# A change to a kernel

A Trainium2 kernel in Tile for eight cores. Each change is traced through the code before it is run; then its result is given, and at the end why.

## The inputs

From the reference program:

~~~python
kernel_name = 'mk_adaln_d2_jaxref_r8_0a9a56'
~~~

The reference program's inputs, by name, type and shape, before any split over the cores:

~~~text
L0_attn_x: bfloat16 [4, 512, 128]
L0_attn_Wqkv: bfloat16 [384, 128]
L0_attn_Wout: bfloat16 [128, 128]
L0_attn_bout: bfloat16 [128]
L0_ffn_rms_w: bfloat16 [128]
L0_ffn_gate_w: bfloat16 [8, 128]
L0_ffn_W1: bfloat16 [8, 128, 512]
L0_ffn_b1: bfloat16 [8, 512]
L0_ffn_W2: bfloat16 [8, 512, 128]
L0_ffn_b2: bfloat16 [8, 128]
L0_c: bfloat16 [4, 128]
L0_wmod: bfloat16 [128, 768]
L1_attn_past_states: bfloat16 [2, 1, 256, 128]
L1_attn_Wq: bfloat16 [128, 128]
L1_attn_bq: bfloat16 [128]
L1_attn_Wk: bfloat16 [128, 128]
L1_attn_bk: bfloat16 [128]
L1_attn_Wv: bfloat16 [128, 128]
L1_attn_bv: bfloat16 [128]
L1_attn_Wo: bfloat16 [128, 128]
L1_attn_bo: bfloat16 [128]
L1_attn_Wrq: bfloat16 [128, 128]
L1_attn_brq: bfloat16 [128]
L1_attn_Wrk: bfloat16 [128, 128]
L1_attn_brk: bfloat16 [128]
L1_attn_Wrv: bfloat16 [128, 128]
L1_attn_brv: bfloat16 [128]
L1_attn_Wg: bfloat16 [256, 128]
L1_attn_bg: bfloat16 [128]
L1_ffn_Wg: bfloat16 [128, 8]
L1_ffn_W1: bfloat16 [8, 128, 512]
L1_ffn_W3: bfloat16 [8, 128, 512]
L1_ffn_W2: bfloat16 [8, 512, 128]
L1_c: bfloat16 [4, 128]
L1_wmod: bfloat16 [128, 768]
~~~

## The kernel

This version passes the check below. Parts that the changes do not touch are left out, as marked.

~~~python
import contextlib
import numpy as np
import concourse.bass as bass
import concourse.tile as tile
from concourse import mybir
from concourse.libnrt import (
    PhysicalAddress,
    get_dma_mask_from_physical,
    logical_to_physical_core_id,
)
F32 = mybir.dt.float32
BF = mybir.dt.bfloat16
FH = mybir.dt.float16
ALU = mybir.AluOpType
ACTF = mybir.ActivationFunctionType
AX = mybir.AxisListType
SCALE = 8.0 ** -0.5
NEG = -1.0e30
def input_shard_spec():
    b = ("core_a", "core_b")
    return {
        "L0_attn_x": (b, None, None),
        "L0_c": (b, None),
        "L1_c": (b, None),
    }
def _tables():
    cols = {}
    parts = []
    off = 0
    def add(name, a):
        nonlocal off
        a = np.asarray(a, np.float32)
        cols[name] = (off, a.shape[1])
        parts.append(a)
        off += a.shape[1]
    p = np.arange(128)
    r = p % 32
    add("ident", np.eye(128))
# ... lines 39 to 53 stand in the diff
def kernel(tc, ins, outs):
    nc = tc.nc
    out = outs[0]
    V, S, G, T = nc.vector, nc.scalar, nc.gpsimd, nc.tensor
    common, cols, percore = _tables()
    groups = [list(range(8))]
    NCOM = common.shape[1]
    com_d = nc.inline_tensor(common, name="com_tab")
    per_d = nc.inline_tensor(percore, name="per_tab")
    pid = nc.partition_id()
    par = pid % 2
    st = contextlib.ExitStack()
# ... lines 66 to 72 stand in the diff
        def big():
            return pbig.tile([128, 2, 512], F32, name="big")
# ... lines 75 to 169 stand in the diff
            r = sp.tile([128, n], F32, name=f"r{n}{nm}")
            G.tensor_tensor(r[:], v[:], mh[:, 0:n], ALU.pow)
            return r
        def stats(aps, nm):
            n = len(aps)
            bs = sp.tile([128, n, 6], F32, name=f"bs{n}{nm}")
            mv = sp.tile([128, n, 2], F32, name=f"mv{n}{nm}")
            for i, a in enumerate(aps):
                V.bn_stats(bs[:, i], a)
                V.bn_aggr(mv[:, i], bs[:, i])
            return mv
        def lnorm(dst_list, aps, nm):
            mv = stats(aps, nm)
            r = rstd(mv[:, :, 1], len(aps), 1e-5, nm)
            for i, a in enumerate(aps):
# ... lines 185 to 190 stand in the diff
            sc = sp.tile([128, 1], F32, name="sc")
            hc = sp.tile([128, 1], F32, name="hc")
            V.tensor_scalar(hc[:], ct[:], 0.5, None, ALU.mult)
            V.scalar_tensor_tensor(sc[:], sg[:], 1.0, hc[:], ALU.add, ALU.mult)
            s3 = wp.tile([128, 3], BF, name="s3" + nm)
            rs = sp.tile([128, 1], F32, name="rs_")
            V.tensor_copy(s3[:, 0:1], sc[:])
            V.tensor_tensor(rs[:], sc[:], s3[:, 0:1], ALU.subtract)
            V.tensor_copy(s3[:, 1:2], rs[:])
            V.tensor_tensor(s3[:, 2:3], rs[:], s3[:, 1:2], ALU.subtract)
            ps = misc()
            for s in range(6):
                for k in range(3):
                    T.matmul(ps[:, s:s + 1], wm[:, s * 128:(s + 1) * 128], s3[:, k:k + 1], start=(k == 0), stop=(k == 2))
            mt = wp.tile([128, 6], F32, name="mt" + nm)
            V.tensor_copy(mt[:], ps[:, 0:6])
            V.tensor_scalar(mt[:, 1:2], mt[:, 1:2], 1.0, None, ALU.add)
            V.tensor_scalar(mt[:, 4:5], mt[:, 4:5], 1.0, None, ALU.add)
            mr = wp.tile([128, 4, 128], F32, name="mr" + nm)
            ps = misc()
            for k in range(3):
                T.matmul(ps[:, 0:512], s3[:, k:k + 1].to_broadcast([128, 128]), wm[:, 256:768], start=(k == 0), stop=(k == 2))
            S.activation(mr[:].rearrange("p s d -> p (s d)"), ps[:], ACTF.Copy)
            V.tensor_scalar(mr[:, 2], mr[:, 2], 1.0, None, ALU.add)
            def clampg(g, n):
                a = sp.tile([128, n], F32, name=f"cga{n}")
                b = sp.tile([128, n], F32, name=f"cgb{n}")
                V.tensor_scalar(b[:], g, -0.25, None, ALU.min)
                V.scalar_tensor_tensor(a[:], g, 0.25, b[:], ALU.max, ALU.subtract)
                V.scalar_tensor_tensor(a[:], g, 0.0, a[:], ALU.is_ge, ALU.mult)
                V.tensor_tensor(g, a[:], b[:], ALU.add)
            clampg(mr[:, 0], 128)
            clampg(mr[:, 3], 128)
            clampg(mt[:, 2:3], 1)
            return mt, mr
        mt0, mr0 = mods(c0, wmod0, "0")
        def replicate(name, src, eng):
            t = wp.tile([128, 4, 4, 32], BF, name=name)
            G.memset(t[:, :, :, 24:32], 0.0)
# ... lines 230 to 236 stand in the diff
            return ps[:, 0:n]
        wq0 = replicate("wq0", trps(wqkv[:, 0]), acopy)
        wk0 = replicate("wk0", trps(wqkv[:, 1]), acopy)
        wv0 = wp.tile([128, 128], BF, name="wv0")
        acopy(wv0[:], trps(wqkv[:, 2]))
        woutT = wp.tile([128, 128], F32, name="woutT")
        acopy(woutT[:], trps(wout[:]))
        gwT = wp.tile([128, 8], F32, name="gwT")
        acopy(gwT[:], trps(gatew[:], 8))
        gcopy = lambda o, i: G.tensor_copy(o, i)
        wrk1 = replicate("wrk1", wl["Wrk"][:], gcopy)
        wk1 = replicate("wk1", wl["Wk"][:], gcopy)
        wq1 = replicate("wq1", wl["Wq"][:], gcopy)
        wrq1 = replicate("wrq1", wl["Wrq"][:], gcopy)
        wo1 = wp.tile([128, 128], F32, name="wo1")
# ... lines 252 to 259 stand in the diff
            S.activation(tv, ps, ACTF.Identity, bias=aug[:, p:p + 1])
            V.scalar_tensor_tensor(dst, tv, sgk[:, p:p + 1], ps, ALU.mult, ALU.add)
        def vsplit(va, kb, n, ps):
            v = ps.rearrange("p (k h e) -> p k h e", k=n, h=16)
            for k in range(n):
                S.activation(va[:, kb + k, :, 0:8], v[:, k], ACTF.Copy)
                V.tensor_tensor(va[:, kb + k, :, 8:16], v[:, k], va[:, kb + k, :, 0:8], ALU.subtract)
        def qsplit(ps):
            t = sp.tile([128, 512], FH, name="qst")
            S.activation(t[:], ps, ACTF.Copy)
# ... lines 270 to 276 stand in the diff
            for hp in range(8):
                g, j0 = hp // 2, 2 * (hp % 2)
                b = big()
                if causal:
                    for i in range(2):
                        T.matmul(b[:, i, W - 256:W], idb[:], mqb[:], start=True, stop=False)
# ... lines 283 to 291 stand in the diff
                    for k in (g - 1, g):
# ... lines 293 to 299 stand in the diff
                V.tensor_tensor(t1[:, p].rearrange("p l h e -> p h l e"), o[:, :, 0:16].rearrange("p h (l e) -> p h l e", l=2),
                                rc[:].unsqueeze(2).unsqueeze(3).to_broadcast([128, 16, 2, 8]), ALU.mult)
            if P == 1:
                ot = po.tile([128, 512], F32, name="o")
                o = ot[:, 0:272].rearrange("p (h e) -> p h e", h=16)
                if causal:
                    slots = [1, 0] if blk == 0 else [3, 2, 1, 0]
                else:
                    slots = [0, 1, 2, 3]
                ns = len(slots)
# ... lines 310 to 325 stand in the diff
                    for i in range(2):
                        for s, kb in enumerate(slots):
                            T.matmul(o[:, 2 * hp + i], pt[:, i, s], va[:, kb, 2 * hp + i], start=(s == 0), stop=(s == ns - 1))
                    yield
                norm(o, 0)
            else:
                for p in range(2):
                    ot = po.tile([128, 512], F32, name="o")
                    o = ot[:, 0:272].rearrange("p (h e) -> p h e", h=16)
                    for un in range(4):
                        g0, j0 = 2 * (un // 2), 2 * (un % 2)
                        b = big()
                        for gg in range(2):
# ... lines 339 to 348 stand in the diff
                                h = 4 * (g0 + gg) + j0 + i
                                for s in range(2):
                                    T.matmul(o[:, h], pt[:, i, 2 * gg + s], va[:, 2 * p + s, h], start=(s == 0), stop=(s == 1))
                        yield
# ... lines 353 to 359 stand in the diff
            yield
        tp = misc()
        for i in range(4):
            T.transpose(tp[:, i * 128:(i + 1) * 128], zf[:, i], idf)
        hf = wp.tile([128, 512], F32, name="hf")
        hTs = wp.tile([128, 2, 512], FH, name="hTs")
        V.tensor_scalar(hf[:], tp[:], mt0[:, 1:2], mt0[:, 0:1], ALU.mult, ALU.add)
        acopy(hTs[:, 0], hf[:])
        V.tensor_tensor(hTs[:, 1], hf[:], hTs[:, 0], ALU.subtract)
        hq = wp.tile([128, 2, 2, 128], FH, name="hq")
        for l in range(2):
            V.tensor_copy(hq[:, l], hTs[:, l].rearrange("p (b a c) -> p c b a", c=2, b=2)[:, bass.ds(par, 1)].rearrange("p c b a -> p (c b) a"))
        def keys(ks, w, srcs, aug_half):
            for gg in range(2):
                for off, parts, n in srcs:
                    b = big()
                    for i in range(2):
                        g = 2 * gg + i
                        for k, a in enumerate(parts):
                            T.matmul(b[:, i, 0:n], w[:, g].rearrange("p j z -> p (j z)"), a, start=(k == 0), stop=(k == len(parts) - 1))
                    if aug_half:
                        for p in range(2):
# ... lines 382 to 387 stand in the diff
                for k, a in enumerate(pl):
# ... lines 389 to 400 stand in the diff
        V.tensor_tensor(gab[:], mr0[:, 0], bout_bc[:], ALU.mult)
        for blk in range(2):
            V.tensor_tensor(xb[:, blk], xo[:, blk], gab[:], ALU.add)
        rmsf = wp.tile([128, 1], F32, name="rmsf")
        V.tensor_copy(rmsf[:], rmsw[:])
        ksr = wp.tile([128, 4, 512], FH, name="ksr")
        prep = {}
        def prep_gen():
            prep["m1"] = mods(c1, wmod1, "1")
            yield
            tp = misc(BF)
            for i in range(4):
                T.transpose(tp[:, i * 128:(i + 1) * 128], past[:, i], idb[:])
            pT = wp.tile([128, 512], BF, name="pT")
            acopy(pT[:], tp[:, 0:512])
# ... lines 416 to 421 stand in the diff
                V.tensor_copy(bf[:, i:i + 1], bl[n][:])
            bop = wp.tile([128, 1], F32, name="bop")
            ps = misc()
            T.matmul(ps[:, 0:1], wl["Wo"][:], bl["bv"][:], start=True, stop=True)
            V.tensor_tensor(bop[:], ps[:, 0:1], bf[:, 1:2], ALU.add)
            bgh = wp.tile([128, 1], F32, name="bgh")
            V.tensor_scalar(bgh[:], bf[:, 3:4], 0.5, None, ALU.mult)
            prep["bop"], prep["bgh"], prep["brv"] = bop, bgh, bf[:, 2:3]
            yield
        x1 = wp.tile([128, 2, 128], F32, name="x1")
        x2 = wp.tile([128, 2, 128], F32, name="x2")
        x3 = wp.tile([128, 2, 128], F32, name="x3")
        def bc_mask(m8):
            b = big()
            bv = b[:].rearrange("p a (e q) -> p (a e) q", e=4)
            for e in range(8):
                T.matmul(bv[:, e], m8[:, e:e + 1].to_broadcast([128, 128]), idh[:], start=True, stop=True)
            return bv
# ... lines 440 to 445 left out
            V.max_index(i8[:], v8[:], lg[:])
            i8f = sp.tile([128, 8], F32, name="i8f")
            V.tensor_copy(i8f[:], i8[:])
            return lg, v8, i8f
        def exchange(blk):
            for arm in tc.SwitchCoreId([mybir.EngineType.Pool], n=512):
                lg = arm.logical
                peer = lg - lg % 8 + ((lg % 8) ^ 1)
                pd = logical_to_physical_core_id(peer, arm.node_id_4, trn_type="TRN2")
                ps_ = logical_to_physical_core_id(lg, arm.node_id_4, trn_type="TRN2")
                pa = PhysicalAddress.from_phys(pd)
                mask = get_dma_mask_from_physical(ps_, pd)
                cc.remote_dma(hTp[:, blk], hT1[:, blk], remote_sem=sem_x[blk], pid=pa.pnc, routing_id=pa.rid, dma_engine_mask=mask)
        def layer0_block(blk):
            ps = misc()
            for g in range(4):
                for l in range(2):
                    T.matmul(ps[:, g * 128:(g + 1) * 128], wq0[:, g].rearrange("p j z -> p (j z)"), hq[:, l, blk], start=(l == 0), stop=(l == 1))
# ... lines 464 to 470 stand in the diff
            T.matmul(ps[:, 0:128], ct[:], woutT[:], start=True, stop=True)
            yield
            t = sp.tile([128, 128], F32, name="t0")
            V.tensor_tensor(t[:], ps[:, 0:128], mr0[:, 0], ALU.mult)
            V.tensor_tensor(x1[:, blk], t[:], xb[:, blk], ALU.add)
            z = sp.tile([128, 128], F32, name="z")
            lnorm([z[:]], [x1[:, blk]], "b")
            yield
            V.tensor_tensor(z[:], z[:], mr0[:, 2], ALU.mult)
            V.tensor_tensor(z[:], z[:], mr0[:, 1], ALU.add)
            mv = stats([z[:]], "c")
            ms = sp.tile([128, 1], F32, name="ms")
            V.scalar_tensor_tensor(ms[:], mv[:, 0, 0:1], mv[:, 0, 0:1], mv[:, 0, 1:2], ALU.mult, ALU.add)
            r = rstd(ms[:], 1, 1e-6, "c")
            yield
            zh = sp.tile([128, 128], F32, name="zh")
            V.tensor_scalar(zh[:], z[:], r[:], None, ALU.mult)
            tp = misc()
            T.transpose(tp[:, 0:128], zh[:], idf)
            xn = sp.tile([128, 128], F32, name="xn")
            S.activation(xn[:], tp[:, 0:128], ACTF.Copy, scale=rmsf[:])
            yield
            xs = sp.tile([128, 2, 128], FH, name="xs")
            V.tensor_copy(xs[:, 0], xn[:])
            V.tensor_tensor(xs[:, 1], xn[:], xs[:, 0], ALU.subtract)
            ps = misc()
            T.matmul(ps[:, 0:8], xn[:], gwT[:], start=True, stop=True)
            lg, v8, i8f = top8(ps[:, 0:8])
            yield
            nm = sp.tile([128, 1], F32, name="nm")
            V.tensor_scalar(nm[:], v8[:, 0:1], -1.0, None, ALU.mult)
            ex = sp.tile([128, 8], F32, name="ex")
            se = sp.tile([128, 1], F32, name="se")
            S.activation(ex[:], lg[:], ACTF.Exp, bias=nm[:], accum_out=se[:])
            rs = sp.tile([128, 1], F32, name="rs")
            V.reciprocal(rs[:], se[:])
            mp = mpad[blk]
            V.tensor_scalar(mp[:, 0:8], iota8, i8f[:, 0:1], None, ALU.is_equal)
            mw = sp.tile([128, 8], F32, name="mw")
            V.tensor_scalar(mw[:], mp[:, 0:8], rs[:], 0.5, ALU.mult, ALU.mult)
            mb = bc_mask(mp[:, 0:8])
            mbs = sp.tile([128, 8, 128], FH, name="mbs")
            acopy(mbs[:], mb)
            ps = misc()
            T.matmul(ps[:, 0:128], mp[:], idh[:], start=True, stop=True)
            mT = sp.tile([128, 128], FH, name="mT")
            acopy(mT[:], ps[:, 0:128])
            yield
            xm = sp.tile([128, 2, 8, 128], FH, name="xm")
            for l in range(2):
                V.tensor_tensor(xm[:, l], mbs[:], xs[:, l].unsqueeze(1).to_broadcast([128, 8, 128]), ALU.mult)
            hp = misc()
# ... lines 523 to 530 stand in the diff
            hsf = sp.tile([128, 512], F32, name="hsf")
            V.scalar_tensor_tensor(hsf[:], th[:], 1.0, hp[:], ALU.add, ALU.mult)
            hs = sp.tile([128, 2, 4, 128], FH, name="hs")
            hsv = hs[:].rearrange("p l c q -> p l (c q)")
            acopy(hsv[:, 0], hsf[:])
            V.tensor_tensor(hsv[:, 1], hsf[:], hsv[:, 0], ALU.subtract)
            yield
            b = big()
            for g in range(2):
                T.matmul(b[:, g], e0[:], b2x[:, 512 * g:512 * g + 512], start=True, stop=False)
                for l in range(2):
                    for fc in range(4):
                        T.matmul(b[:, g].rearrange("p (e d) -> p e d", e=4), hs[:, l, fc], w2[:, 4 * g:4 * g + 4, fc], start=False, stop=(l == 1 and fc == 3))
# ... lines 544 to 552 stand in the diff
            yield
            z1 = sp.tile([128, 128], F32, name="z")
            lnorm([z1[:]], [x2[:, blk]], "d")
            tp = misc()
# ... lines 557 to 562 stand in the diff
            exchange(blk)
            yield
        def run(*gens):
            live = list(gens)
            while live:
                for g in list(live):
                    try:
                        next(g)
                    except StopIteration:
                        live.remove(g)
        def skew(n, g):
# ... lines 574 to 587 stand in the diff
        yo = wp.tile([128, 2, 128], BF, name="yo")
        def qproj(w, parts, bi):
            ps = misc()
            for g in range(4):
                for k, a in enumerate(parts):
                    T.matmul(ps[:, g * 128:(g + 1) * 128], w[:, g].rearrange("p j z -> p (j z)"), a, start=(k == 0), stop=False)
                T.matmul(ps[:, g * 128:(g + 1) * 128], biasq[:, bi, g * 128:(g + 1) * 128], e0[:], start=False, stop=True)
            return qsplit(ps[:])
        def layer1_block(blk):
# ... lines 597 to 603 stand in the diff
            T.matmul(ps[:, 0:128], wo1[:], ct[:], start=True, stop=True)
            yield
            oT = sp.tile([128, 128], F32, name="oT")
            V.tensor_scalar(oT[:], ps[:, 0:128], bop[:], None, ALU.add)
            os_ = sp.tile([128, 2, 128], FH, name="os")
            V.tensor_copy(os_[:, 0], oT[:])
            V.tensor_tensor(os_[:, 1], oT[:], os_[:, 0], ALU.subtract)
# ... lines 611 to 617 stand in the diff
            V.tensor_copy(rTh[:], rT[:])
            ps = misc()
            for l in range(2):
                T.matmul(ps[:, 0:128], wg2[:, 0], os_[:, l], start=(l == 0), stop=False)
            T.matmul(ps[:, 0:128], wg2[:, 1], rTh[:], start=False, stop=True)
            tg = sp.tile([128, 128], F32, name="tg")
            S.activation(tg[:], ps[:, 0:128], ACTF.Tanh, scale=0.5, bias=bgh[:])
            yield
            df = sp.tile([128, 128], F32, name="df")
            V.tensor_tensor(df[:], rT[:], oT[:], ALU.subtract)
            V.scalar_tensor_tensor(df[:], tg[:], 1.0, df[:], ALU.add, ALU.mult)
            V.scalar_tensor_tensor(df[:], df[:], 0.5, oT[:], ALU.mult, ALU.add)
            mx = sp.tile([128, 128], F32, name="mx")
            V.tensor_scalar(mx[:], df[:], mt1[:, 2:3], None, ALU.mult)
            tp = misc()
            T.transpose(tp[:, 0:128], mx[:], idf)
            yield
            V.tensor_tensor(x3[:, blk], x2[:, blk], tp[:, 0:128], ALU.add)
            z = sp.tile([128, 128], F32, name="z")
            lnorm([z[:]], [x3[:, blk]], "e")
            tp = misc()
            T.transpose(tp[:, 0:128], z[:], idf)
            yield
            xf3 = sp.tile([128, 128], F32, name="xn")
            V.tensor_scalar(xf3[:], tp[:, 0:128], mt1[:, 4:5], mt1[:, 3:4], ALU.mult, ALU.add)
            xn = sp.tile([128, 128], FH, name="xn3")
            acopy(xn[:], xf3[:])
            ps = misc()
            T.matmul(ps[:, 0:8], xf3[:], wgt[:], start=True, stop=True)
            lg, v8, i8f = top8(ps[:, 0:8])
            yield
            dd = sp.tile([128, 1], F32, name="dd")
            V.tensor_tensor(dd[:], v8[:, 0:1], v8[:, 1:2], ALU.subtract)
            th = sp.tile([128, 1], F32, name="th1")
            S.activation(th[:], dd[:], ACTF.Tanh, scale=0.5)
            wa = sp.tile([128, 1], F32, name="wa")
            V.tensor_scalar(wa[:], th[:], 0.5, 0.5, ALU.mult, ALU.add)
            wb = sp.tile([128, 1], F32, name="wb")
            V.tensor_scalar(wb[:], th[:], -0.5, 0.5, ALU.mult, ALU.add)
            ma = sp.tile([128, 8], F32, name="ma")
            V.tensor_scalar(ma[:], iota8, i8f[:, 0:1], wa[:], ALU.is_equal, ALU.mult)
            mb_ = sp.tile([128, 8], F32, name="mb_")
            V.tensor_scalar(mb_[:], iota8, i8f[:, 1:2], wb[:], ALU.is_equal, ALU.mult)
# ... lines 661 to 678 stand in the diff
                for fc in range(4):
                    T.matmul(y, g[:, fc], f2[:, e, fc], start=(e == 0 and fc == 0), stop=(e == 7 and fc == 3))
                yield
            t = sp.tile([128, 128], F32, name="t0")
            V.tensor_tensor(t[:], y, mr1[:, 3], ALU.mult)
            V.tensor_tensor(yo[:, blk], t[:], x3[:, blk], ALU.add)
            yield
        run(layer1_block(0), skew(9, layer1_block(1)))
        outv = out.rearrange("b (k a c) d -> b a c k d", c=2, k=2)
        nc.sync.dma_start(out=outv[0][:, 0], in_=yo[:])
        for arm in tc.SwitchCoreId([mybir.EngineType.Pool], n=512):
            lg = arm.logical
            rk = lg % 8
            if rk != 0:
                pd = logical_to_physical_core_id(lg - rk, arm.node_id_4, trn_type="TRN2")
                ps_ = logical_to_physical_core_id(lg, arm.node_id_4, trn_type="TRN2")
                pa = PhysicalAddress.from_phys(pd)
                mask = get_dma_mask_from_physical(ps_, pd)
                cc.remote_dma(every[:, rk], yo[:].rearrange("p k d -> p (k d)"), remote_sem=sem_g, pid=pa.pnc, routing_id=pa.rid, dma_engine_mask=mask)
            else:
                cc.wait_inc(sem_g, 16 * 3 + 8 * 4, acquire=[every[:]])
        ev = every[:].rearrange("p (b c) (k d) -> p b c k d", c=2, k=2)
        nc.sync.dma_start(out=outv[0][:, 1], in_=ev[:, 0, 1])
        for i in range(2, 8):
            b, k = i // 2, i % 2
            (nc.sync if k else S).dma_start(out=out.rearrange("b (k a c) d -> b k a c d", c=2, k=2)[b, k], in_=ev[:, b, :, k])
~~~

## The check

Each version is built for the chip and then run in the instruction-level simulator with its race detector on. The run must end, and the outputs must be finite and agree with the reference within bounds. A version can fail by a data race, a semaphore race, a deadlock, NaN or inf, wrong values, a read of memory that it has not written, or a refusal by the build. The simulator fills memory that was never written with NaN and refuses most reads of bytes that still belong to an earlier tile. Tile gives a tile its slot at its first write; tiles of one tag take their slots in the order in which the code first writes them, while other ready work may be reordered; a deadlock over slots is found when the kernel is built.

## Change 1, to the kernel above

~~~diff
--- before.py
+++ after.py
@@ -39,15 +39,15 @@
     add("sgq", -1.0 * ((r >= 8) & (r < 16))[:, None])
     sk = -1.0 * ((r >= 16) & (r < 24))
     add("sgk", np.stack([sk + (r == 24), sk + (r == 25)], 1))
+    add("hm", np.stack([p // 32 == j for j in range(4)], 1))
     add("aug", np.stack([r == 24, r == 25], 1))
     add("e0", np.broadcast_to(p[:, None] == 0, (128, 128)))
     add("iota8", np.broadcast_to(np.arange(8), (128, 8)))
-    mk = np.zeros((2, 128, 192), np.float32)
+    mk = np.zeros((2, 128, 64), np.float32)
     mq = np.zeros((2, 128, 256), np.float32)
     for c in range(2):
         a = np.arange(64)
-        m = np.where(p[:, None] <= 2 * a[None] + c, 0.0, NEG)
-        mk[c, :, 0:128] = np.concatenate([m, m], 1)
+        mk[c] = np.where(p[:, None] <= 2 * a[None] + c, 0.0, NEG)
         mq[c] = np.where(np.arange(256)[None] <= 2 * p[:, None] + c, 0.0, NEG)
     common = np.concatenate(parts, 1)
     return common, cols, np.concatenate([mk, mq], 2)
@@ -66,7 +66,6 @@
     with st:
         wp = st.enter_context(tc.sbuf_pool(name="w", bufs=1))
         sp = st.enter_context(tc.sbuf_pool(name="s", bufs=2))
-        pp = st.enter_context(tc.sbuf_pool(name="pt", bufs=3))
         pbig = st.enter_context(tc.psum_pool(name="pbig", bufs=2))
         po = st.enter_context(tc.psum_pool(name="po", bufs=2))
         pm = st.enter_context(tc.psum_pool(name="pm", bufs=2))
@@ -75,95 +74,59 @@
         def misc(dt=F32):
             return pm.tile([128, 512 if dt == F32 else 1024], dt, name="misc")
         x0 = ins["L0_attn_x"]
-        xf = wp.tile([128, 4, 128], BF, name="xf")
-        nc.sync.dma_start(out=xf[:], in_=x0[0].rearrange("(t p) d -> p t d", p=128))
-        com = wp.tile([128, NCOM], F32, name="com")
-        S.dma_start(out=com[:], in_=com_d[:, :])
-        def load(name, shape, ap, eng=None):
-            t = wp.tile(shape, BF, name=name)
-            (eng or nc.sync).dma_start(out=t[:], in_=ap)
+        SY = nc.sync
+        def load(name, shape, ap, eng=None, dt=BF):
+            t = wp.tile(shape, dt, name=name)
+            (eng or SY).dma_start(out=t[:], in_=ap)
             return t
-        wqkv = load("wqkv", [128, 3, 128], ins["L0_attn_Wqkv"].rearrange("(s e) d -> e s d", s=3), S)
-        c0 = load("c0", [128, 1], ins["L0_c"].rearrange("o k -> k o"))
-        wmod0 = load("wmod0", [128, 768], ins["L0_wmod"][:, :])
-        per = wp.tile([128, 448], F32, name="per")
-        G.dma_start(out=per[:], in_=per_d[bass.ds(par, 1)].rearrange("o p f -> (o p) f"))
-        xo = wp.tile([128, 2, 128], BF, name="xo")
-        G.dma_start(out=xo[:], in_=x0[0].rearrange("(b a c) d -> a c b d", c=2, b=2)[:, bass.ds(par, 1)].rearrange("a c b d -> a (c b) d"))
-        c1 = load("c1", [128, 1], ins["L1_c"].rearrange("o k -> k o"), S)
-        wout = load("wout", [128, 128], ins["L0_attn_Wout"][:, :], S)
-        gatew = load("gatew", [8, 128], ins["L0_ffn_gate_w"][:, :], S)
         def col(name, v, eng=None):
             return load(name, [128, 1], v.rearrange("(d o) -> d o", o=1), eng)
+        xf = load("xf", [128, 4, 128], x0[0].rearrange("(t p) d -> p t d", p=128))
+        com = load("com", [128, NCOM], com_d[:, :], S, F32)
+        c0 = load("c0", [128, 1], ins["L0_c"].rearrange("o k -> k o"))
+        wqkv = load("wqkv", [128, 3, 128], ins["L0_attn_Wqkv"].rearrange("(s e) d -> e s d", s=3), S)
+        wmod0 = load("wmod0", [128, 768], ins["L0_wmod"][:, :])
+        per = load("per", [128, 320], per_d[bass.ds(par, 1)].rearrange("o p f -> (o p) f"), G, F32)
+        xo = load("xo", [128, 2, 128], x0[0].rearrange("(b a c) d -> a c b d", c=2, b=2)[:, bass.ds(par, 1)].rearrange("a c b d -> a (c b) d"), G)
+        wout = load("wout", [128, 128], ins["L0_attn_Wout"][:, :])
+        gatew = load("gatew", [8, 128], ins["L0_ffn_gate_w"][:, :])
         bout_bc = load("bout_bc", [128, 128], ins["L0_attn_bout"].rearrange("(o d) -> o d", o=1).to_broadcast([128, 128]))
         rmsw = col("rmsw", ins["L0_ffn_rms_w"])
-        past = load("past", [128, 4, 128], ins["L1_attn_past_states"].rearrange("q b (t p) d -> p (q b t) d", p=128), S)
+        past = load("past", [128, 4, 128], ins["L1_attn_past_states"].rearrange("q b (t p) d -> p (q b t) d", p=128))
         wl = {}
-        for n in ("Wrk", "Wrv", "Wq", "Wk", "Wv", "Wo", "Wrq"):
+        for n in ("Wrk", "Wrv"):
             wl[n] = load("l1" + n, [128, 128], ins["L1_attn_" + n][:, :])
         w1 = load("w1", [128, 8, 512], ins["L0_ffn_W1"].rearrange("e d f -> d e f"))
-        w2 = load("w2", [128, 8, 4, 128], ins["L0_ffn_W2"].rearrange("e (c f) d -> f e c d", c=4), S)
+        w2 = load("w2", [128, 8, 4, 128], ins["L0_ffn_W2"].rearrange("e (f c) d -> f e c d", c=4))
+        c1 = load("c1", [128, 1], ins["L1_c"].rearrange("o k -> k o"))
+        wmod1 = load("wmod1", [128, 768], ins["L1_wmod"][:, :])
+        for n in ("Wq", "Wk", "Wv", "Wo", "Wrq"):
+            wl[n] = load("l1" + n, [128, 128], ins["L1_attn_" + n][:, :])
+        wg2 = load("wg2", [128, 2, 128], ins["L1_attn_Wg"].rearrange("(s d) e -> d s e", s=2))
+        bl = {}
+        for n in ("bv", "bo", "brv", "bg"):
+            bl[n] = col("l1" + n, ins["L1_attn_" + n])
+        wgate1 = load("wgate1", [128, 8], ins["L1_ffn_Wg"][:, :])
         b1p = wp.tile([128, 512], BF, name="b1p")
         b2p = wp.tile([128, 1024], BF, name="b2p")
         biasq = wp.tile([128, 2, 512], BF, name="biasq")
-        G.memset(b1p[:], 0.0)
-        G.memset(b2p[:], 0.0)
-        G.memset(biasq[:], 0.0)
-        nc.sync.dma_start(out=b1p[0:8, :], in_=ins["L0_ffn_b1"][:, :])
-        nc.sync.dma_start(out=b2p[0:1, :], in_=ins["L0_ffn_b2"].rearrange("(o e) d -> o (e d)", o=1))
-        for i, n in enumerate(("bq", "brq")):
-            for r in range(3):
-                nc.sync.dma_start(out=biasq[0:1, i].rearrange("p (h z) -> p h z", z=32)[:, :, 8 * r:8 * r + 8],
-                                  in_=ins["L1_attn_" + n].rearrange("(o h e) -> o h e", o=1, e=8))
-        wg2 = load("wg2", [128, 2, 128], ins["L1_attn_Wg"].rearrange("(s d) e -> d s e", s=2))
-        bl = {}
-        for n in ("bv", "bo", "brv", "bg"):
-            bl[n] = col("l1" + n, ins["L1_attn_" + n], S)
-        wmod1 = load("wmod1", [128, 768], ins["L1_wmod"][:, :], S)
-        wgate1 = load("wgate1", [128, 8], ins["L1_ffn_Wg"][:, :], S)
-        f1 = load("f1", [128, 8, 512], ins["L1_ffn_W1"].rearrange("e d f -> d e f"))
-        f3 = load("f3", [128, 8, 512], ins["L1_ffn_W3"].rearrange("e d f -> d e f"), S)
-        f2 = load("f2", [128, 8, 4, 128], ins["L1_ffn_W2"].rearrange("e (c f) d -> f e c d", c=4))
         def tab(name):
             o, n = cols[name]
             return com[:, o:o + n]
         hT1 = wp.tile([128, 2, 2, 128], FH, name="hT1")
         hTp = wp.tile([128, 2, 2, 128], FH, name="hTp")
         every = wp.tile([128, 8, 256], BF, name="every")
-        G.memset(every[:], 0.0)
+        V.memset(every[:], 0.0)
         cc = st.enter_context(tc.collective(replica_groups=groups, shared_outs=[hTp[:], every[:]], sems=3))
         sem_x = cc.sems[0:2]
         sem_g = cc.sems[2]
         idf = tab("ident")
-        idh = wp.tile([128, 128], FH, name="idh")
-        G.tensor_copy(idh[:], idf)
+        mh = wp.tile([128, 8], F32, name="mh")
+        V.memset(mh[:], -0.5)
         idb = wp.tile([128, 128], BF, name="idb")
         V.tensor_copy(idb[:], idf)
-        mkb = wp.tile([128, 192], BF, name="mkb")
-        mqb = wp.tile([128, 256], BF, name="mqb")
-        sgq, sgk, aug, iota8 = tab("sgq"), tab("sgk"), tab("aug"), tab("iota8")
-        e0 = wp.tile([128, 128], BF, name="e0")
-        G.tensor_copy(e0[:], tab("e0"))
-        mh = wp.tile([128, 8], F32, name="mh")
-        G.memset(mh[:], -0.5)
-        mpl_s, mpl_r, mpad = [], [], []
-        for blk in range(2):
-            a = wp.tile([128, 4, 4, 32], FH, name=f"mpls{blk}")
-            G.memset(a[:], 0.0)
-            mpl_s.append(a)
-            a = wp.tile([128, 4, 4, 32], FH, name=f"mplr{blk}")
-            G.memset(a[:], 0.0)
-            mpl_r.append(a)
-            a = wp.tile([128, 128], FH, name=f"mpad{blk}")
-            G.memset(a[:], 0.0)
-            mpad.append(a)
-        ptc = []
-        for i in range(3):
-            a = wp.tile([128, 2, 4, 128], FH, name=f"ptc{i}")
-            G.memset(a[:, :, 0, 0:64], 0.0)
-            ptc.append(a)
-        G.tensor_copy(mkb[:], per[:, 0:192])
-        G.tensor_copy(mqb[:], per[:, 192:448])
+        sgq, sgk, aug, iota8, hm = tab("sgq"), tab("sgk"), tab("aug"), tab("iota8"), tab("hm")
+        acopy = lambda o, i: S.activation(o, i, ACTF.Copy)
         def rstd(ms_ap, n, eps, nm):
             v = sp.tile([128, n], F32, name=f"v{n}{nm}")
             V.tensor_scalar(v[:], ms_ap, eps, None, ALU.add)
@@ -185,6 +148,52 @@
                 V.tensor_scalar(dst_list[i], a, mv[:, i, 0:1], r[:, i:i + 1], ALU.subtract, ALU.mult)
         zf = wp.tile([128, 4, 128], F32, name="zf")
         lnorm([zf[:, i] for i in range(4)], [xf[:, i] for i in range(4)], "a")
+        idh = wp.tile([128, 128], FH, name="idh")
+        G.tensor_copy(idh[:], idf)
+        mkb = wp.tile([128, 64], BF, name="mkb")
+        mqb = wp.tile([128, 256], BF, name="mqb")
+        G.tensor_copy(mqb[:], per[:, 64:320])
+        G.tensor_copy(mkb[:], per[:, 0:64])
+        mpl_s, mpl_r, mpad = [], [], []
+        for blk in range(2):
+            a = wp.tile([128, 4, 4, 32], FH, name=f"mpls{blk}")
+            G.memset(a[:], 0.0)
+            mpl_s.append(a)
+        ptc = []
+        for i in range(4):
+            a = wp.tile([128, 2, 4, 128], FH, name=f"ptc{i}")
+            G.memset(a[:, :, 0, 0:64], 0.0)
+            ptc.append(a)
+        pt_n = [0]
+        def next_pt():
+            pt_n[0] += 1
+            return ptc[pt_n[0] % 4]
+        va0 = wp.tile([128, 4, 16, 17], FH, name="va0")
+        var = wp.tile([128, 4, 16, 17], FH, name="var")
+        va1 = wp.tile([128, 4, 16, 17], FH, name="va1")
+        for a in (va0, var, va1):
+            G.memset(a[:, :, :, 16:17], 1.0)
+        e0 = wp.tile([128, 128], BF, name="e0")
+        G.tensor_copy(e0[:], tab("e0"))
+        for blk in range(2):
+            a = wp.tile([128, 4, 4, 32], FH, name=f"mplr{blk}")
+            G.memset(a[:], 0.0)
+            mpl_r.append(a)
+            a = wp.tile([128, 128], FH, name=f"mpad{blk}")
+            G.memset(a[:], 0.0)
+            mpad.append(a)
+        G.memset(b1p[:], 0.0)
+        G.memset(b2p[:], 0.0)
+        G.memset(biasq[:], 0.0)
+        SY.dma_start(out=b1p[0:8, :], in_=ins["L0_ffn_b1"][:, :])
+        SY.dma_start(out=b2p[0:1, :], in_=ins["L0_ffn_b2"].rearrange("(o e) d -> o (e d)", o=1))
+        for i, n in enumerate(("bq", "brq")):
+            for r in range(3):
+                SY.dma_start(out=biasq[0:1, i].rearrange("p (h z) -> p h z", z=32)[:, :, 8 * r:8 * r + 8],
+                             in_=ins["L1_attn_" + n].rearrange("(o h e) -> o h e", o=1, e=8))
+        f1 = load("f1", [128, 8, 512], ins["L1_ffn_W1"].rearrange("e d f -> d e f"))
+        b2x = b2p
+        G.tensor_scalar(b2x[:], b2p[:], 2.0, None, ALU.mult)
         def mods(ct, wm, nm):
             sg = sp.tile([128, 1], F32, name="sg")
             S.activation(sg[:], ct[:], ACTF.Tanh, scale=0.5)
@@ -230,7 +239,6 @@
             for r in range(3):
                 eng(t[:, :, :, 8 * r:8 * r + 8], src.rearrange("p (g j e) -> p g j e", g=4, j=4))
             return t
-        acopy = lambda o, i: S.activation(o, i, ACTF.Copy)
         def trps(src, n=128):
             ps = misc(BF)
             T.transpose(ps[:, 0:n], src, idb[0:n, 0:n])
@@ -252,8 +260,6 @@
         gcopy(wo1[:], wl["Wo"][:])
         wgt = wp.tile([128, 8], F32, name="wgt")
         gcopy(wgt[:], wgate1[:])
-        b2x = wp.tile([128, 1024], BF, name="b2x")
-        G.tensor_scalar(b2x[:], b2p[:], 2.0, None, ALU.mult)
         def ksplit(dst, ps, n, w, p):
             t = sp.tile([128, 2, 512], FH, name="kst")
             tv = t[:, 0:n, 0:w]
@@ -270,7 +276,7 @@
             q = sp.tile([128, 4, 128], FH, name="qs")
             V.scalar_tensor_tensor(q[:].rearrange("p g q -> p (g q)"), t[:], sgq[:, 0:1], ps, ALU.mult, ALU.add)
             return q
-        def attend(res, qs, ks, va, P, causal, blk):
+        def attend(res, qs, kz, va, P, causal, blk):
             mpl = (mpl_s if P == 1 else mpl_r)[blk]
             cq = sp.tile([128, 4, 128], FH, name="cq")
             W = 256 if causal and blk == 0 else 512
@@ -283,9 +289,8 @@
                 for c_ in ((W - 256, 0) if causal else (0,))[:W // 256]:
                     n_ = 256 if causal else W
                     for i in range(2):
-                        r = 32 * (j0 + i)
-                        T.matmul(b[:, i, c_:c_ + n_], qs[r:r + 32, g], ks[r:r + 32, g, c_:c_ + n_],
-                                 start=not (causal and c_ == W - 256), stop=True, tile_position=(r, 0))
+                        T.matmul(b[:, i, c_:c_ + n_], qs[:, g], kz[:, 2 * hp + i, c_:c_ + n_],
+                                 start=not (causal and c_ == W - 256), stop=True)
                 V.tensor_reduce(mpl[:, g, j0:j0 + 2, 24:24 + P], b[:, :, 0:W].rearrange("p a (q t) -> p a q t", q=P), AX.X, ALU.max, negate=True)
                 if hp % 4 == 3:
                     mps = misc()
@@ -293,7 +298,7 @@
                         T.matmul(mps[:, k * 128:(k + 1) * 128], mpl[:, k].rearrange("p j z -> p (j z)"), idh[:], start=True, stop=True)
                     V.tensor_tensor(cq[:, g - 1:g + 1], mps[:, (g - 1) * 128:(g + 1) * 128].rearrange("p (g q) -> p g q", q=128), qs[:, g - 1:g + 1], ALU.add)
                 yield
-            t1 = sp.tile([128, P, 2, 16, 8], F32, name="t1_%d" % P)
+            t1 = sp.tile([128, 2, 2, 16, 8], F32, name="t1")[:, 0:P]
             def norm(o, p):
                 rc = sp.tile([128, 16], F32, name="rc")
                 V.reciprocal(rc[:], o[:, :, 16])
@@ -310,16 +315,14 @@
                 for hp in range(8):
                     g, j0 = hp // 2, 2 * (hp % 2)
                     b = big()
-                    if causal:
-                        for i in range(2):
-                            T.matmul(b[:, i, 64:256], idb[:], mkb[:], start=True, stop=False)
                     for s, kb in enumerate(slots):
                         q0 = 64 if causal and s == 0 else 0
                         for i in range(2):
-                            r = 32 * (j0 + i)
-                            T.matmul(b[:, i, s * 128 + q0:(s + 1) * 128], ks[r:r + 32, g, kb * 128:(kb + 1) * 128],
-                                     cq[r:r + 32, g, q0:128], start=not (causal and s < 2), stop=not (causal and s == 0), tile_position=(r, 0))
-                    pt = ptc[hp % 3] if causal else pp.tile([128, 2, 4, 128], FH, name="pt")
+                            T.matmul(b[:, i, s * 128 + q0:(s + 1) * 128], kz[:, 2 * hp + i, kb * 128:(kb + 1) * 128],
+                                     cq[:, g, q0:128], start=True, stop=not (causal and s < 2))
+                            if causal and s < 2:
+                                T.matmul(b[:, i, 64 + 64 * s:128 + 64 * s], idb[:], mkb[:], start=False, stop=True)
+                    pt = next_pt()
                     ptf = pt[:].rearrange("p a k q -> p a (k q)")
                     c0_ = 64 if causal else 0
                     S.activation(ptf[:, :, c0_:128 * ns], b[:, :, c0_:128 * ns], ACTF.Exp, scale=SCALE)
@@ -339,10 +342,9 @@
                             for s in range(2):
                                 kb = 2 * p + s
                                 for i in range(2):
-                                    r = 32 * (j0 + i)
-                                    T.matmul(b[:, i, gg * 256 + s * 128:gg * 256 + (s + 1) * 128], ks[r:r + 32, g0 + gg, kb * 128:(kb + 1) * 128],
-                                             cq[r:r + 32, g0 + gg], start=True, stop=True, tile_position=(r, 0))
-                        pt = pp.tile([128, 2, 4, 128], FH, name="pt")
+                                    T.matmul(b[:, i, gg * 256 + s * 128:gg * 256 + (s + 1) * 128], kz[:, 4 * (g0 + gg) + j0 + i, kb * 128:(kb + 1) * 128],
+                                             cq[:, g0 + gg], start=True, stop=True)
+                        pt = next_pt()
                         S.activation(pt[:].rearrange("p a k q -> p a (k q)"), b[:], ACTF.Exp, scale=SCALE)
                         for gg in range(2):
                             for i in range(2):
@@ -353,7 +355,7 @@
                     norm(o, p)
             ps = misc()
             n = 2 * P
-            tv = t1[:].rearrange("p a l h e -> p (a l) (h e)")
+            tv = t1.rearrange("p a l h e -> p (a l) (h e)")
             for k in range(n):
                 T.matmul(ps[:, 0:128], tv[:, k], idf, start=(k == 0), stop=(k == n - 1))
             res.append(ps[:, 0:128])
@@ -382,6 +384,13 @@
                             ksplit(ks[:, 2 * gg:2 * gg + 2, 256 * p:256 * p + 256], b[:, :, 256 * p:256 * p + 256], 2, 256, p)
                     else:
                         ksplit(ks[:, 2 * gg:2 * gg + 2, off:off + n], b[:, :, 0:n], 2, n, 0)
+        def variants(kz, ks, hs, c0_, n, eng):
+            for h in hs:
+                if eng(h) == "act":
+                    S.activation(kz[:, h, c0_:c0_ + n], ks[:, h // 4, c0_:c0_ + n], ACTF.Copy, scale=hm[:, h % 4:h % 4 + 1])
+                else:
+                    V.tensor_scalar(kz[:, h, c0_:c0_ + n], ks[:, h // 4, c0_:c0_ + n], hm[:, h % 4:h % 4 + 1], None, ALU.mult)
+        mixed = lambda h: "act" if h % 4 == 3 else "dve"
         def values(va, kb, w, parts):
             ps = misc()
             for i, pl in enumerate(parts):
@@ -389,12 +398,11 @@
                     T.matmul(ps[:, i * 128:(i + 1) * 128], a, w, start=(k == 0), stop=(k == len(pl) - 1))
             vsplit(va, kb, len(parts), ps[:, 0:128 * len(parts)])
         ks0 = wp.tile([128, 4, 512], FH, name="ks0")
+        kz0 = wp.tile([128, 16, 512], FH, name="kz0")
+        kzr = wp.tile([128, 16, 512], FH, name="kzr")
+        kz1 = kz0
         keys(ks0, wk0, [(0, [hTs[:, 0], hTs[:, 1]], 512)], False)
-        va0 = wp.tile([128, 4, 16, 17], FH, name="va0")
-        var = wp.tile([128, 4, 16, 17], FH, name="var")
-        va1 = wp.tile([128, 4, 16, 17], FH, name="va1")
-        for a in (va0, var, va1):
-            G.memset(a[:, :, :, 16:17], 1.0)
+        variants(kz0, ks0, range(16), 0, 512, mixed)
         values(va0, 0, wv0[:], [[hTs[:, l, kb * 128:(kb + 1) * 128] for l in range(2)] for kb in range(4)])
         xb = wp.tile([128, 2, 128], F32, name="xb")
         gab = wp.tile([128, 128], F32, name="gab")
@@ -416,6 +424,9 @@
             yield
             keys(ksr, wrk1, [(0, [pT[:]], 512)], True)
             yield
+            for h in range(0, 16, 2):
+                variants(kzr, ksr, range(h, h + 2), 0, 512, lambda h: "dve")
+                yield
             values(var, 0, wl["Wrv"][:], [[pT[:, kb * 128:(kb + 1) * 128]] for kb in range(4)])
             bf = wp.tile([128, 4], F32, name="bf")
             for i, n in enumerate(("bv", "bo", "brv", "bg")):
@@ -464,7 +475,7 @@
             qs = qsplit(ps[:])
             yield
             res = []
-            yield from attend(res, qs, ks0, va0, 1, True, blk)
+            yield from attend(res, qs, kz0, va0, 1, True, blk)
             ct = sp.tile([128, 128], F32, name="ct")
             acopy(ct[:], res[0])
             ps = misc()
@@ -523,8 +534,8 @@
             for fc in range(4):
                 for e in range(8):
                     for l in range(2):
-                        T.matmul(hp[:, fc * 128:(fc + 1) * 128], w1[:, e, fc * 128:(fc + 1) * 128], xm[:, l, e], start=(e == 0 and l == 0), stop=False)
-                T.matmul(hp[:, fc * 128:(fc + 1) * 128], b1p[:, fc * 128:(fc + 1) * 128], mT[:], start=False, stop=True)
+                        T.matmul(hp[:, fc * 128:(fc + 1) * 128], w1[:, e].rearrange("p (f c) -> p c f", c=4)[:, fc], xm[:, l, e], start=(e == 0 and l == 0), stop=False)
+                T.matmul(hp[:, fc * 128:(fc + 1) * 128], b1p[:].rearrange("p (f c) -> p c f", c=4)[:, fc], mT[:], start=False, stop=True)
             yield
             th = sp.tile([128, 512], F32, name="th")
             S.activation(th[:], hp[:], ACTF.Tanh, scale=0.5)
@@ -544,9 +555,11 @@
             yield
             bv = b[:].rearrange("p a (e d) -> p (a e) d", e=4)
             acc = [sp.tile([128, 128], F32, name=f"acc{i}") for i in range(2)]
-            V.tensor_scalar(acc[0][:], bv[:, 0], mw[:, 0:1], None, ALU.mult)
-            for e in range(1, 8):
-                V.scalar_tensor_tensor(acc[e % 2][:], bv[:, e], mw[:, e:e + 1], acc[1 - e % 2][:], ALU.mult, ALU.add)
+            for k in range(2):
+                V.tensor_scalar(acc[k][:], bv[:, k], mw[:, k:k + 1], None, ALU.mult)
+            for e in range(2, 8):
+                V.scalar_tensor_tensor(acc[e % 2][:], bv[:, e], mw[:, e:e + 1], acc[e % 2][:], ALU.mult, ALU.add)
+            V.tensor_tensor(acc[1][:], acc[0][:], acc[1][:], ALU.add)
             t = sp.tile([128, 128], F32, name="t0")
             V.tensor_tensor(t[:], acc[1][:], mr0[:, 3], ALU.mult)
             V.tensor_tensor(x2[:, blk], t[:], x1[:, blk], ALU.add)
@@ -557,6 +570,7 @@
             T.transpose(tp[:, 0:128], z1[:], idf)
             yield
             h1 = sp.tile([128, 128], F32, name="h1")
+            mt1 = prep["m1"][0]
             V.tensor_scalar(h1[:], tp[:, 0:128], mt1[:, 1:2], mt1[:, 0:1], ALU.mult, ALU.add)
             V.tensor_copy(hT1[:, blk, 0], h1[:])
             V.tensor_tensor(hT1[:, blk, 1], h1[:], hT1[:, blk, 0], ALU.subtract)
@@ -574,14 +588,16 @@
             for _ in range(n):
                 yield
             yield from g
-        for _ in prep_gen():
-            pass
+        run(layer0_block(0), skew(9, layer0_block(1)), skew(12, prep_gen()))
         mt1, mr1 = prep["m1"]
-        run(layer0_block(0), skew(9, layer0_block(1)))
+        f3, f2 = w1, w2
+        SY.dma_start(out=f3[:], in_=ins["L1_ffn_W3"].rearrange("e d f -> d e f"))
+        SY.dma_start(out=f2[:], in_=ins["L1_ffn_W2"].rearrange("e (f c) d -> f e c d", c=4))
         for blk in range(2):
             cc.wait_inc(sem_x[blk], 16, acquire=[hTp[:, blk]])
-        ks1 = wp.tile([128, 4, 512], FH, name="ks1")
+        ks1 = ks0
         keys(ks1, wk1, [(256 * i, [s[:, :, l] for l in range(2)], 256) for i, s in enumerate((hT1, hTp))], False)
+        variants(kz1, ks1, range(16), 0, 512, mixed)
         for i, s in enumerate((hT1, hTp)):
             values(va1, 2 * i, wl["Wv"][:], [[s[:, k, l] for l in range(2)] for k in range(2)])
         bop, bgh, brv = prep["bop"], prep["bgh"], prep["brv"]
@@ -597,7 +613,7 @@
             qs = qproj(wq1, [hT1[:, blk, l] for l in range(2)], 0)
             yield
             res = []
-            yield from attend(res, qs, ks1, va1, 1, False, blk)
+            yield from attend(res, qs, kz1, va1, 1, False, blk)
             ct = sp.tile([128, 128], F32, name="ct")
             acopy(ct[:], res[0])
             ps = misc()
@@ -611,7 +627,7 @@
             qs = qproj(wrq1, [os_[:, 0], os_[:, 1]], 1)
             yield
             res = []
-            yield from attend(res, qs, ksr, var, 2, False, blk)
+            yield from attend(res, qs, kzr, var, 2, False, blk)
             rT = sp.tile([128, 128], F32, name="rT")
             V.tensor_scalar(rT[:], res[0], 0.5, brv, ALU.mult, ALU.add)
             rTh = sp.tile([128, 128], FH, name="rTh")
@@ -661,18 +677,18 @@
             m8 = sp.tile([128, 8], FH, name="m8")
             V.tensor_tensor(m8[:], ma[:], mb_[:], ALU.add)
             mb = bc_mask(m8[:])
-            xm = sp.tile([128, 8, 128], FH, name="xm1")
-            V.tensor_tensor(xm[:], mb, xn[:].unsqueeze(1).to_broadcast([128, 8, 128]), ALU.mult)
+            xm = sp.tile([128, 2, 8, 128], FH, name="xm")[:, 0]
+            V.tensor_tensor(xm, mb, xn[:].unsqueeze(1).to_broadcast([128, 8, 128]), ALU.mult)
             yield
             yt = po.tile([128, 512], F32, name="o")
             y = yt[:, 0:128]
             for e in range(8):
                 b = big()
                 for fc in range(4):
-                    T.matmul(b[:, 0, fc * 128:(fc + 1) * 128], f1[:, e, fc * 128:(fc + 1) * 128], xn[:], start=True, stop=True)
+                    T.matmul(b[:, 0, fc * 128:(fc + 1) * 128], f1[:, e].rearrange("p (f c) -> p c f", c=4)[:, fc], xn[:], start=True, stop=True)
                 for fc in range(4):
-                    T.matmul(b[:, 1, fc * 128:(fc + 1) * 128], f3[:, e, fc * 128:(fc + 1) * 128], xm[:, e], start=True, stop=True)
-                sl = sp.tile([128, 512], F32, name="sl")
+                    T.matmul(b[:, 1, fc * 128:(fc + 1) * 128], f3[:, e].rearrange("p (f c) -> p c f", c=4)[:, fc], xm[:, e], start=True, stop=True)
+                sl = sp.tile([128, 512], F32, name="th")
                 S.activation(sl[:], b[:, 0], ACTF.Silu)
                 g = sp.tile([128, 4, 128], FH, name="g")
                 V.tensor_tensor(g[:].rearrange("p c q -> p (c q)"), b[:, 1], sl[:], ALU.mult)
~~~

### Trace

1. Hunks in order.
   - Tables: new `hm`; `mk` shrinks from 192 to 64 columns.
   - Pool `pt` is dropped. Loads are reordered, `per` becomes 320 wide, and some loads change queue.
   - `every` and `mh` are now set by `V.memset`.
   - Memsets and copies move after `lnorm`. There are four `ptc` tiles handed out by `next_pt`, and `b2x = b2p`.
   - `attend` uses `kz` with full 128-row contractions; the mask matmul comes after the score. Tag `t1` is merged.
   - `variants` fills `kz0` and `kzr`; `kz1 = kz0`, `ks1 = ks0`.
   - W1/W2 chunks change from `(c f)` to `(f c)`. Two accumulators are used in the expert sum.
   - `prep_gen` is interleaved with layer 0. `f3, f2 = w1, w2` are reloaded. Tags `xm` and `th` are shared with layer 1.

2. Tables. `hm` stacks four [128] vectors on axis 1, giving [128,4], so `hm[:, h % 4:h % 4 + 1]` is in range. `concatenate([mk, mq], 2)` is 64 + 256 = 320, which matches `per`. `mqb` reads 64:320 (256 wide) and `mkb` reads 0:64. No index is left from the old 448 layout.

3. Space. New: `kz0` and `kzr` at 16·512·2 = 16 KiB each, plus a fourth `ptc` at 2 KiB, 34 KiB in all. Gone: `f3` 8, `f2` 8, `ks1` 4, `pt` 3·2 = 6, `b2x` 2, `xm1` 2·2 = 4, `sl` 2·2 = 4, `t1_1` 2·1 = 2, so 38 KiB. The total shrinks. PSUM pools are unchanged.

4. Does full contraction give one head's score? `kz[:, h]` is `ks[:, h // 4]` times `hm[:, h % 4]`, so it keeps rows 32j to 32j+31 and zeroes the rest. In the max pass, `2 * hp + i`: hp=0 gives heads 0,1 with g=0; hp=3 gives 6,7 with g=1, j0=2, and 4g+j0+i = 6,7; hp=7 gives 14,15 with g=3. All agree. For P=2, un=3: g0=2, j0=2, gg=1, i=1 gives 4·3+3 = 15. Multiplying by 1.0 or 0.0 in FH is exact.

5. The other 96 rows are now read too: could a zero meet NaN? `cq[:, g-1:g+1]` is written on all partitions at hp=3 (g 0,1) and hp=7 (g 2,3), before the second loop. `qs` is written whole. `mpl` is memset whole before its columns 24 on are filled. The maxima are over sets that hold at least one allowed key (t=0 satisfies the mask for every row), so no −1e30 reaches the FH tile. The products are zero.

6. Mask after the score. s=0: q0=64, the score writes b[:, i, 64:128] with start, then the mask adds on 64 + 0 : 128. s=1: the score writes 128:256 with start, then the mask adds on 128:192. The old `mk` put m on columns 64:192 and zeros on 192:256, the same places. The Trainium skill's PSUM page says a start clears the bits of the whole bank: s=1's start clears those of 64:128, but that group has already received its mask. Later slots likewise start only after both masks. i=0 and i=1 are separate banks, since 512 fp32 is 2 KiB. Within each pair, the mask's columns have their bits set by the score just before, so it adds.

   Columns 192:256 never see a stop flag. The skill says `last_mm` has no observable effect; in the old code columns 64:128 also ended on a matmul with stop false.

7. `ptc` rotation. Causal units write from column 64 and rely on zeros in slot 0, columns 0:64. Non-causal units write everything. Do any non-causal units run before the last causal one? `attend(..., False, ...)` occurs only in `layer1_block`, traced after `run(layer0_block(0), ...)` ends; `prep_gen` calls no `attend`. For blk 0, ns=2: Exp writes 64:256 and the matmuls read slots 0 and 1 only. The zeros hold. Four tiles shared by two blocks bring write-after-read waits, which Tile tracks on the named tiles.

8. `t1` is now an access pattern: `sp.tile(...)[:, 0:P]`, and `t1.rearrange` matches that. For P=1, only a=0 is written by `norm(o, 0)` and n=2 slices are read. For P=2, both are written and four are read. Each block holds one `t1` at a time, so two blocks fit two slots.

9. Buffer reuse. `ks1 = ks0` is rewritten by `keys` in full (2 sources × 256 columns, both gg), then `variants` fills all 16 heads of `kz0`. Both follow layer 0 in program order, so the same-tile hazards are tracked. `kzr` is filled in eight pairs, 0 to 15, from `ksr` after `keys(ksr, ...)`. `f3` and `f2` reloads follow every `w1`/`w2` read in the code.

   `b2x`: memset, DMA to row 0, then in-place doubling on Pool, in that order. Its only other reader multiplies by `e0`. The same DMA order holds for `b1p`.

10. Chunk order. Output row f of chunk c is hidden unit 4f+c, for `w1` and `b1p` alike (`"p (f c) -> p c f"`). `w2` loads `"e (f c) d -> f e c d"`, so `w2[f, e, c]` is the row for 4f+c. `f1`, `f3` and `f2` follow the same rule. The stationary operand steps 4 elements within a partition, which stays in the row. All consistent.

11. Expert sum. acc0 takes e=0,2,4,6 and acc1 takes 1,3,5,7, in place; the final add goes into acc1, which `mr0[:, 3]` then scales. One PSUM input each.

12. Interleaving `prep_gen`. Is `prep["m1"]` set when layer 0 reads it? `skew(12, ...)` runs `mods` around the 13th trip. Block 0 spends 8 trips in the max loop and 8 in the exp loop before `woutT`, with many more before `h1`. It is set, and the local `mt1` assignment avoids the later outer name.

   Slots: `misc` has two, and three generators take them; the two `layer0_block` generators may hold one over a yield. Does any holder need a later `misc` to release? The `ps` before `t0`, `hp`, and the `tp`s before `xn` and `h1` are read by operations whose other inputs are written earlier (`mr0`, `rmsf`, `mt1`). `prep_gen`'s `keys`, `mods` and `values` show no yield between writing and reading. A waiting third tile is therefore served once a ready reader runs. `big`: the `w2` result is held over one yield and needs only `mw` and `acc`. Apart from `misc`, the tags used by `mods` and `ksplit` are not shared with layer 0's held tiles. No cycle.

13. `V.memset(every[:], 0.0)` precedes `tc.collective(..., shared_outs=[hTp[:], every[:]])`. The memset is now on VectorE; the order before a peer's remote write rests on the collective's ready signals depending on the tile's earlier accesses. Tile's dependency tracking is per tile, not per engine, but the collective's inside is not printed, so this closes less firmly. The remote sends and wait counts are unchanged.

14. Operand rules. `S.activation(..., ACTF.Copy, scale=hm[...])` uses a [128,1] fp32 scale, which ScalarE takes. `V.tensor_scalar` takes the same pointer. In layer 1, `xm` has one PSUM input, `mb`. GpSimd's new in-place op is in SBUF. `sl` under tag `th` has layer 0's shape and type.

15. Weighing. No fault survives. The riskiest new access is the masked accumulation in one bank, closed by `start=False` on columns the score has just set. Next come the three-generator slot order and the VectorE memset before the collective. The forecast is that the version passes.

Verdict before the run: it passes the check (chance of passing: 83 in 100).

### Result

The version passed the check.

## Why change 1 passed

A near version failed with a data race:

~~~text
concourse.bass_interp.WorkerRaceCondition: Worker process crashed during simulation: 1 (exit code 1)
Worker 1 raised bass_rust.RaceCondition: Multi-core race on every_179: prior op issued by core 0, current op issued by core 4 (detected on core 0)
WRITE(every_179) without proper synchronization with prior op WRITE(every_179) which is core 0 Pool instruction #29, but this WRITE is only synchronized with core 0 Pool instructions through #4.
Prior Instruction I-254 :  PL Memset wait:S[DMAHOSTGEN0_88]>=16 out=[dt.bfloat16@every_179_set:[[2048, 128], [1, 2048]]] mode=Const constant=0  layer=timed_kernel
[cut]
~~~

From that version to this one:

~~~diff
--- before.py
+++ after.py
@@ -117,4 +117,5 @@
         hTp = wp.tile([128, 2, 2, 128], FH, name="hTp")
         every = wp.tile([128, 8, 256], BF, name="every")
+        V.memset(every[:], 0.0)
         cc = st.enter_context(tc.collective(replica_groups=groups, shared_outs=[hTp[:], every[:]], sems=3))
         sem_x = cc.sems[0:2]
@@ -194,5 +195,4 @@
         b2x = b2p
         G.tensor_scalar(b2x[:], b2p[:], 2.0, None, ALU.mult)
-        G.memset(every[:], 0.0)
         def mods(ct, wm, nm):
             sg = sp.tile([128, 1], F32, name="sg")
~~~

The place that could break most easily is the zeroing of `every`, because other cores write this tile through `cc.remote_dma(every[:, rk], ...)`. No wait in the receiver by itself orders a peer's write after a local memset. `cc.wait_inc(sem_g, 16 * 3 + 8 * 4, acquire=[every[:]])` orders only this core's later accesses.

In the passing version `V.memset(every[:], 0.0)` stands directly before `tc.collective(..., shared_outs=[hTp[:], every[:]], sems=3)`.

The near version instead had `G.memset(every[:], 0.0)` after the `b2x` scaling, well after that line. Its message names the pair: the prior op is core 0's Pool instruction #29, the Memset of `every_179`, and core 4's write is synchronized with core 0's Pool only through #4. Likely the readiness that peers receive is taken where the collective is opened, so it covers earlier writes only.

The rule therefore comes from the message and the two differing places: where nothing else orders a peer's write after it, a local write to a shared output that the peer's write has to follow must precede the opening of the collective. Moving to VectorE did no harm in this run, presumably because the order is carried by the tile's dependency. The kernel before the change also had its `G.memset` ahead of the collective, and that protected it. The pass shows only the simulator's view.

On a chip. No chip run of this version is shown, and a pass in the simulator leaves that open.

The trace in hindsight. Step 13 decided it: it tied the memset of `every` to the collective's readiness. Step 15 named that last of its three risks, after the masked accumulation and the slot order; the near version's race shows it was the live risk. The result settles step 13's doubt, that it "closes less firmly", for this order in the simulator, and also step 12's slot order among three generators, since the build found no deadlock. Step 13 rested on the unprinted inside of the collective.

To carry over. When initialisation of a tile listed in `shared_outs` is moved or given to another engine, check that it still stands before the `tc.collective` call, because in the near version the later memset was not ordered with a peer's remote write.
